# A change to a kernel

A Trainium2 kernel in raw Bass for eight cores. Each change is traced through the code before it is run; then its result is given, and at the end why.

## The inputs

From the reference program:

~~~python
kernel_name = 'mk_vit_tower_d2_tok_img256_r4_9b9c5b'
~~~

The reference program's inputs, by name, type and shape, before any split over the cores:

~~~text
x: float32 [64, 64, 64, 1]
L0_tok_p_w: float32 [32, 3]
L0_tok_p_b: float32 [32]
L0_tok_fw: float32 [4, 2, 32, 32, 12, 12, 2]
L0_tok_w1_w: float32 [4, 32, 32]
L0_tok_w1_b: float32 [4, 32]
L0_tok_w2_w: float32 [4, 32, 32]
L0_tok_w2_b: float32 [4, 32]
L0_tok_q1_w: float32 [4, 32]
L0_tok_q1_b: float32 [4]
L0_tok_q2_w: float32 [1, 4]
L0_tok_q2_b: float32 [1]
L0_attn_W_Q: float32 [64, 64]
L0_attn_W_K: float32 [64, 64]
L0_attn_W_V: float32 [64, 64]
L0_ffn_gate_w: float32 [64, 8]
L0_ffn_gate_b: float32 [8]
L0_ffn_W1: float32 [8, 64, 128]
L0_ffn_b1: float32 [8, 128]
L0_ffn_W2: float32 [8, 128, 64]
L0_ffn_b2: float32 [8, 64]
L1_attn_Wq: float32 [64, 64]
L1_attn_Wk: float32 [64, 64]
L1_attn_Wv: float32 [64, 64]
L1_attn_Wo: float32 [64, 64]
L1_ffn_router_w: float32 [8, 64]
L1_ffn_w1: float32 [8, 64, 64]
L1_ffn_b1: float32 [8, 64]
L1_ffn_w2: float32 [8, 64, 64]
L1_ffn_b2: float32 [8, 64]
~~~

## The kernel

This version passes the check below. Parts that the changes do not touch are left out, as marked.

~~~python
import concourse.bass as bass
from concourse import mybir
from contextlib import ExitStack
import numpy as np
CORES = 8
B, S, C, L, M, MID = 64 // CORES, 64, 32, 4, 12, 4
BH, BQ = 2, 4
KX, KY = 2 * M, M
K4, KXI = 4, 6
KX3, KXP = 3, 2
KYG, J4 = 3, 4
OG, O4, Y32 = 8, 4, 32
OP, O2, KYP = 16, 2, 16
COLS = B * S
SLAB = K4 * 2 * B * KXI
KSLAB = SLAB // K4
ROW = O4 * KY
J2, JP = 2, 2
KY_ORDER = [J4 * g + J2 * p + j for p in range(JP) for g in range(KYG) for j in range(J2)]
PAIRS = B // 2
PADDED = 64
LO = 64
D, E, TILES = 64, 8, 4
GT = TILES * 128
# ... lines 25 to 31 stand in the diff
PAD, HID = 4, 4
RING, Y_RING = 3, 4
GAMMA, THETA, EPS, MIN_SUM = 0.96875, 10000.0, 1e-5, 1e-12
T_SCALE, U_SCALE, F_SCALE, Q_SCALE = 4.0, 8.0, 8.0, 16.0
R_SCALE = T_SCALE * U_SCALE
G_SCALE = R_SCALE * F_SCALE
GS_SCALE, X_SCALE = 4.0, 8.0
H_SCALE = R_SCALE * Q_SCALE
FIRST = {"xT": (S, COLS), "first_y": (S, 2 * KY)}
# ... lines 41 to 47 stand in the diff
        "fwd_y_h": (128, 48), "fwd_y_l": (128, 48), "fwd_x_h": (128, 192), "fwd_x_l": (128, 192)}
W64 = {"wqk0": 128, "wqks0": 128, "wv0": 64, "gate_w0": E, "w1_0": E * 128, "wqk1": 128, "gate_w1": E, "w1_1": E * D}
W64_AT = {n: sum(list(W64.values())[:k]) for k, n in enumerate(W64)}
W64_N = sum(W64.values())
TOKEN = {"rope_cos": (128, D), "rope_sin": (128, D), "mask0": (128, 128), "mask1": (128, 128), "wv1_l": (64, 128), "wo1": (64, D),
         "gate_b": (128, E), "b1_0": (128, E), "b1_1": (128, E // 2)}
SPLIT = {"w64": (64, W64_N), "w2_0": (128, 512), "w2_1": (128, 512), "b2": (1, 2 * E * D)}
PACKS = {"first": FIRST, "fwd": FWD, "lift": LIFT, "rows": ROWS, "rest": REST, "half": HALF, "token": TOKEN, "split": SPLIT}
PADDED_PACKS = ("rows", "lift")
# ... lines 57 to 60 left out
def dft_constants():
    n = np.arange(S)
    kx = np.concatenate([np.arange(M), np.arange(S - M, S)])
    ky = np.arange(KY)
# ... lines 65 to 69 left out
    c4, s4 = cx.reshape(K4, KXI, S), sx.reshape(K4, KXI, S)
    fwd_x = np.zeros((BH, S, 2, K4, BH, 2, KXI))
# ... lines 72 to 97 left out
    dc_s = np.zeros((B, 2, KXI))
# ... lines 99 to 120 left out
def token_constants():
    n = np.arange(S)
    inv_freq = (1.0 / np.float32(THETA) ** (np.arange(0, D, 2, dtype=np.float32) / np.float32(D))).astype(np.float32)
    ang = (n.astype(np.float32)[:, None] * inv_freq[None, :]).astype(np.float64)
    cos = np.repeat(np.cos(ang).T, 2, axis=0)
    sin = np.repeat(np.sin(ang).T, 2, axis=0)
# ... lines 127 to 131 left out
    f = lambda a: np.ascontiguousarray(a, dtype=np.float32)
# ... lines 133 to 135 left out
def allocate(nc, ctx, d):
    f32, f16 = mybir.dt.float32, mybir.dt.float16
    sb = lambda n, s, t=f32: ctx.enter_context(nc.sbuf_tensor(n, s, t))
    t = Tiles()
    t.pack = {n: sb("pack_" + n, [128 if n in PADDED_PACKS else rows(p), columns(p)], f16 if n == "half" else f32) for n, p in PACKS.items() if n != "split"}
    t.c = {}
    def views(name, area):
        at = 0
        for n, (used, cols) in PACKS[name].items():
            t.c[n] = area[0:128 if name in PADDED_PACKS else used, at:at + cols]
            at += cols
    for n in t.pack:
# ... lines 148 to 154 stand in the diff
    t.y = sb("y_spectrum", [128, KYG, B, PADDED])
    t.ys = [sb(f"y_split_{i}", [128, PAIRS, C, KYP], f16) for i in "hl"]
    t.zeros = sb("zeros", [128, 1], f16)
    t.t1 = [sb(f"t1_{i}", [128, 2, 2, COLS], f16) for i in "hl"]
    t.r = [sb(f"r_{i}", [128, OG, 2, COLS], f16) for i in "hl"]
    t.gs = [sb(f"gs_{i}", [128, BQ, 2, KY, C], f16) for i in "hl"]
    t.q = [sb(f"q_{i}", [128, 2, OP, MID, Y32], f16) for i in "hl"]
    t.q_full = sb("q_full", [128, OP, MID, Y32])
    t.acc = sb("head_acc", [128, 2, COLS])
    t.g0 = sb("image_y_spectrum", [128, BQ, 2, KY])
    t.a_mid, t.a_rep = sb("q1_w2", [C, OP * L * MID]), sb("q1_w2_spread", [128, OP, L, MID])
    t.w_img, t.gl, t.g2, t.q2c = sb("w_image", [128, 1]), sb("grid_left", [3, 2, 128]), sb("grid_part", [128, 128]), sb("q2_spread", [128, Y32])
    t.tok = sb("tok", [128, TILES, D])
    flat = lambda a: a[:].rearrange("p a b c d -> p (a b c d)")
    area, used = flat(t.modes[0]), [0]
    def view(n, p=128):
        a = area[0:p, used[0]:used[0] + n]
        used[0] += n
# ... lines 173 to 175 left out
    area, used = flat(t.modes[1]), [0]
    t.prod = [view(GT).rearrange("p (t n) -> p t n", t=TILES) for _ in range(HID)]
    t.hid = view(HID * GT).rearrange("p (j n) -> p j n", j=HID)
    area, used = flat(t.s_bd), [0]
# ... lines 180 to 185 left out
    area, used = t.p[:].rearrange("p a b c -> p (a b c)"), [0]
    t.hid_h, t.hid_l = (view(HID * GT // 2).bitcast(f16).rearrange("p (j n) -> p j n", j=HID) for _ in "hl")
    t.g_full = [t.p[:].rearrange("p a b c -> p (a b c)")[:, n * BQ * 96:(n + 1) * BQ * 96].rearrange("p (n o) -> p n o", o=O4) for n in range(2)]
    t.ties = [sb(f"ties{i}", [128, TILES, PAD + E]) for i in range(3)]
    t.minus_half, t.warm = sb("minus_half", [128, ST]), sb("warm", [128, 1])
    t.w64_h, t.w64_l = sb("w64_h", [128, W64_N], f16), sb("w64_l", [128, W64_N], f16)
    t.w2_h, t.w2_l = (sb("w2_0" + i, [128, 512], f16) for i in "hl")
    t.wvo_h, t.wvo_l = sb("wvo_h", [128, D], f16), sb("wvo_l", [128, D], f16)
    t.b2hl = sb("b2hl", [33, 2, E * D], f16)
    t.ones = sb("ones33", [33, 128], f16)
    return t
def build_program(nc, d, out):
    f32 = mybir.dt.float32
    ALU, ACT, X_AXIS = mybir.AluOpType, mybir.ActivationFunctionType, mybir.AxisListType.X
    with ExitStack() as ctx:
        sem = lambda n: ctx.enter_context(nc.semaphore(n))
        t = allocate(nc, ctx, d)
        c = t.c
# ... lines 204 to 210 stand in the diff
        HID_BANKS, Y_BANKS = (T0, T1, U0), (U1, G0, G1, Q1)
        UNITS = L * OG
        SUMS = 5
        ld_first, ld_fwd, ld_lift, ld_rest, ld_half, ld_img = (sem(n + "_loaded") for n in ("first", "fwd", "lift", "rest", "half", "head_images"))
        ld_token, ld_split = sem("token_constants_loaded"), sem("token_weights_loaded")
        ld_modes = [[sem(f"mode_weights{i}_{g}_loaded") for g in range(KYG)] for i in range(2)]
        zeroed, bd_zeroed = sem("y_places_zeroed"), sem("block_diagonal_zeroed")
        warm, rows_zeroed, lift_zeroed = sem("zeros_to_multiply"), sem("bias_rows_zeroed"), sem("lift_rows_zeroed")
        g0_ps, g0_sb, e_ps, e_sb = sem("image_y_product"), sem("image_y_copied"), sem("image_xy_product"), sem("image_xy_copied")
        a_ps, a_sb, ar_ps, ar_sb = sem("q1_w2_product"), sem("q1_w2_copied"), sem("q1_w2_spread_product"), sem("q1_w2_spread_copied")
        bias_sum, head_w, head_ps, grid_ps, grid_sb = sem("bias_summed"), sem("head_weights_copied"), sem("head_weights_product"), sem("grid_product"), sem("grid_copied")
        q2_sb, acc_img, acc_rdy = sem("q2_spread_ready"), sem("head_image_weighted"), sem("head_start_ready")
# ... lines 223 to 229 stand in the diff
        w1_ps, y_high, y_low = sem("w1_product"), sem("y_high"), sem("y_low")
        t_ps, t_high, t_low = sem("t_product"), sem("t_high"), sem("t_low")
        u_ps, r_high, r_low = sem("u_product"), sem("r_high"), sem("r_low")
        g_ps, g_high, g_low = sem("g_product"), sem("g_high"), sem("g_low")
        g_full, gp_high, gp_low = sem("g_copied"), sem("g_high_by_pool"), sem("g_low_by_pool")
        q_ps, q_out = sem("q_product"), sem("q_sums_copied")
        head_sum, head_relu, f_ps, tok_rdy = sem("head_sum"), sem("head_relu"), sem("head_product"), sem("tokens_ready")
        tw_split, wvo_ps, wvo_sb = sem("token_weights_split"), sem("wvo_product"), sem("wvo_split")
        ts = {n: sem("token_" + n) for n in ("bn", "var", "dev", "rstd", "x", "tr", "xh", "xl", "qk", "rope", "q", "k", "v", "vc", "sc", "att", "ctx", "h", "lg", "lgc",
                                             "gate_step", "shifted", "tanh", "hid", "high", "low", "y", "prod", "pair", "sum", "memset")}
        stored = sem("output_stored")
        GROUPS = KYG * KX3
        def products_copied(eng, l, n):
            if n % 2 == 0:
                eng.wait_ge(p_act, l * 5 + n // 2 + 1)
            else:
# ... lines 246 to 251 stand in the diff
            return QB if l < L - 1 else GB
        def experts_of(n):
            return (E, D, 0) if n == 0 else (E // 2, 2 * D, E)
        with nc.Block() as block:
            @block.sync
            def _(sp):
                sp.dma_start(t.pack["first"][:], d["first"]).then_inc(ld_first, 16)
# ... lines 259 to 271 left out
                for l in range(2, L):
# ... lines 273 to 281 left out
            def _(pool):
# ... lines 283 to 303 left out
                def head_share(l):
                    for h in range(2):
                        pool.wait_ge(q_out, 2 * (l - 1) + h + 1)
                        pool.wait_ge(acc_rdy, 2 * l)
                        P.tensor_tensor(t.acc[:, h], t.acc[:, h], t.q_sum[:, h], ALU.add).then_inc(acc_rdy, 1)
# ... lines 309 to 314 left out
                for h in range(2):
# ... lines 316 to 318 left out
                    P.tensor_tensor(v, v, t.g2[:, None, S * h:S * h + S].broadcast_to((128, B, S)), ALU.add).then_inc(acc_rdy, 1)
# ... lines 320 to 348 left out
                def pair_sum(k):
                    pool.wait_ge(ts["prod"], k + 2)
                    a, b = weighted(t, 0, k), weighted(t, 0, k + 1)
                    P.tensor_tensor(a, a, b, ALU.add).then_inc(ts["pair"], 1)
# ... lines 353 to 365 left out
                for s in range(STREAMS):
                    pool.wait_ge(ts["rope"], 2 * (s + 1))
                    P.tensor_tensor(t.q_t[:, SC * s:SC * s + SC], t.rope_a[0:64, SC * s:SC * s + SC], t.rope_b[0:64, SC * s:SC * s + SC], ALU.add).then_inc(ts["q"], 1)
# ... lines 369 to 373 left out
                P.tensor_tensor(t.tok[:], t.tok[:], t.x, ALU.add).then_inc(ts["h"], 1)
                experts(1)
                for k in range(2):
                    pool.wait_ge(ts["prod"], E + k + 1)
                    P.tensor_tensor(t.prod[k][:, :, 0:D], t.prod[k][:, :, 0:D], t.prod[k][:, :, D:2 * D], ALU.add).then_inc(ts["pair"], 1)
                pool.wait_ge(ts["pair"], 5)
                P.tensor_tensor(t.prod[0][:, :, 0:D], t.prod[0][:, :, 0:D], t.prod[1][:, :, 0:D], ALU.add).then_inc(ts["pair"], 1)
                pool.wait_ge(ts["prod"], E + 3)
                P.tensor_tensor(t.prod[2][:, :, 0:D], t.prod[2][:, :, 0:D], t.prod[2][:, :, D:2 * D], ALU.add).then_inc(ts["pair"], 1)
            @block.tensor
            def _(pe):
                mm, tr = nc.tensor.matmul, nc.tensor.transpose
# ... lines 386 to 391 left out
                for q in range(BQ):
                    last = mm(T0[:, 2 * KY * q:2 * KY * (q + 1)], c["xT"][:, 128 * q:128 * q + 128], c["first_y"], start=True, stop=True)
                last.then_inc(g0_ps, 1)
                keep_warm(WARM_FIRST)
                pe.wait_ge(ld_fwd, 16)
                pe.wait_ge(g0_sb, 1)
                for q in range(BQ):
                    for k in range(2):
                        last = mm(slab(Q0, q)[0:KY], t.g0[:, q, k], c["fwd_x_f"][:, 96 * k:96 * k + 96], start=(k == 0), stop=(k == 1))
                last.then_inc(e_ps, 1)
                keep_warm(WARM_SECOND)
                def head_weights():
                    pe.wait_ge(ld_rest, 16)
                    for l in range(L):
                        last = mm(Q0[0:C, 384 + MID * l:384 + MID * l + MID], c["w2_c"][:, C * l:C * l + C], c["q1_t"], start=True, stop=True)
                    last.then_inc(a_ps, 1)
                    pe.wait_ge(bias_sum, 1)
                    mm(Q0[:, 0:1], c["q1a"], c["p0"], start=True, stop=True)
                    mm(Q0[0:3, 256:384], c["p12"], c["q1a"], start=True, stop=True).then_inc(head_ps, 1)
                def head_spread():
                    pe.wait_ge(a_sb, 1)
                    mm(Q0[:, 256:512], c["odd_even"], t.a_mid[:], start=True, stop=True).then_inc(ar_ps, 1)
                def head_grid():
                    pe.wait_ge(head_w, 2)
                    pe.wait_ge(ar_sb, 1)
                    for h in range(2):
                        last = mm(Q0[:, 128 + S * h:128 + S * h + S], t.gl[:, h], c["grid_r"], start=True, stop=True)
                    last.then_inc(grid_ps, 1)
                def lift(l, g):
                    if l == 0:
                        pe.wait_ge(e_sb, 1)
# ... lines 423 to 449 stand in the diff
                            for p in range(KXP):
                                o = MIX[g][x3][64 * p:64 * p + 64, 0:256].rearrange("p (c j o) -> p c j o", c=2, j=J4)
                                last = mm(o[:, :, j], t.s_bd[:, g, j, :, 2 * x3 + p], t.modes[l % 2][:, g, j, 2 * x3 + p], start=True, stop=True)
                        last.then_inc(mix_ps, 1)
                def to_channels(l, g, k):
                    for x3 in range(KX3):
                        products_copied(pe, l, g * KX3 + x3)
                    products_copied(pe, l, KX3 + g if k == 0 else 2 * KX3 + g)
                    for x3 in range(KX3):
                        last = tr((LEFT, RIGHT)[k][g][:, 128 * x3:128 * x3 + 128], t.p[:, g, x3, 128 * k:128 * k + 128], c["ident"])
                    last.then_inc(y_ps[k], 1)
                def w1_mix(l, q):
# ... lines 462 to 464 left out
                    for g in range(KYG):
                        for p in range(JP):
                            own = slice(64 * p, 64 * p + 64)
                            last = mm(w1_out(q)[:, :, p, J2 * g:J2 * g + J2], t.y[own, g, 2 * q:2 * q + 2].rearrange("p b n -> p (b n)"), c["w1_bd"][own, 64 * l:64 * l + 64],
                                      start=True, stop=(g + p > 0))
                            if g + p == 0:
                                mm(w1_out(q)[:, :, 0, 0], c["dc_y"][0:64], c["bias_rows"][0:64, C * (L + l):C * (L + l) + C], start=False, stop=True)
# ... lines 472 to 484 left out
                def u_product(l, n):
# ... lines 486 to 492 left out
                    for step, (a, b, k) in enumerate((a, b, k) for a, b in ((0, "h"), (0, "l"), (1, "h")) for k in range(2)):
                        if step == 4:
                            pe.wait_ge(t_low, l * OG // 2 + n // 2 + 1)
                        for i in range(2):
                            if step == 0 and n >= 2:
                                pe.wait_ge(r_low, 2 * (l * OG + n - 2) + i + 1)
                            own = slice(32 * (2 * (n % 2) + i), 32 * (2 * (n % 2) + i) + 32)
# ... lines 500 to 514 left out
                def q_product(l, n, pairs=(0, 1)):
                    first, final = n == 0 and l < L - 1, n == OG - 1 and l != L - 2
# ... lines 517 to 521 left out
                    pe.wait_ge(r_low, 2 * (l * OG + (n if l == L - 1 else OG - 1) + (0 if last_unit else 1)))
                    if last_unit:
                        pe.wait_ge(r_high, 2 * UNITS)
                    for i in pairs:
                        for step, (a, b) in enumerate(((0, 0), (0, 1), (1, 0))):
                            if last_unit and a == 1:
                                pe.wait_ge(r_low, 2 * (l * OG + n) + i + 1)
                            for h in range(2):
                                half = slice(64 * h, 64 * h + 64)
                                last = mm(QB[h], t.q[b][half, l % 2, 2 * n + i].rearrange("p m y -> p (m y)"), t.r[a][half, n, i],
                                          start=(first and i == 0 and step == 0), stop=(final and i == 1 and step == 2))
                    if 1 in pairs:
                        last.then_inc(q_ps, 1)
                def d_product(l, g):
                    pe.wait_ge(g_low, l * (OG - GP))
                    pe.wait_ge(gp_low, l * GP)
                    for q in range(BQ):
                        i = 0
                        for k in range(2):
                            for a, b in ((0, "h"), (1, "h"), (0, "l")):
                                last = mm(slab(LEFT[g], q), t.gs[a][:, q, k, J4 * g:J4 * g + J4].rearrange("p j o -> p (j o)"), c["fwd_x_" + b][:, 96 * k:96 * k + 96], start=(i == 0), stop=(i == 5))
                                i += 1
                    last.then_inc(d_ps, 1)
                for l in range(L):
                    share = iter([(n, h) for n in range(OG) for h in range(2)])
                    def fill(count):
                        for _ in range(count):
                            if l > 0:
                                n, h = next(share)
                                q_product(l - 1, n, (h,))
                            else:
                                keep_warm(WARM_FILL)
                    if l > 0:
                        fill(2)
                        for g in range(KYG):
# ... lines 557 to 567 stand in the diff
                        to_channels(l, g, k)
# ... lines 569 to 575 stand in the diff
                    for q in range(PAIRS):
# ... lines 577 to 583 stand in the diff
                    if l == 0:
                        head_grid()
# ... lines 586 to 592 stand in the diff
                            t_product(l, n // 2 + 1)
                        if n >= 1 and l < L - 1:
                            g_product(l, n - 1)
                        if n >= 1 and l == L - 1:
                            q_product(l, n - 1)
                    if l < L - 1:
                        g_product(l, OG - 1)
                q_product(L - 1, OG - 1)
                pe.wait_ge(q2_sb, 1)
                for s in range(STREAMS):
                    for h in range(2):
                        pe.wait_ge(head_relu, 2 * s + h + 1)
                        for k in range(ST):
                            last = mm(UB[s][:, D * k + Y32 * h:D * k + Y32 * h + Y32], t.acc[:, h, 128 * (ST * s + k):128 * (ST * s + k) + 128], t.q2c[:], start=True, stop=True)
# ... lines 607 to 610 left out
                def token_transposes(m):
                    for s in range(STREAMS):
                        pe.wait_ge(ts["x"], STREAMS * m + s + 1)
                        for k in range(ST):
                            last = tr(TB[s][0:64, 128 * k:128 * k + 128], t.x[:, ST * s + k], c["ident"])
                        last.then_inc(ts["tr"], 1)
                    keep_warm(WARM_SHORT)
                def attention(n):
                    token_transposes(2 * n)
                    for s in range(STREAMS):
                        pe.wait_ge(ts["xl"], STREAMS * 2 * n + s + 1)
                        xs = t.xs[:, SC * s:SC * s + SC]
                        for o, name in ((UB[s], f"wqk{n}"), (GB[s], "wqks0"))[:2 - n]:
                            mm(o[:, 0:SC], w(name, 0), xs, start=True, stop=False)
                            mm(o[:, 0:SC], w(name, 1), xs, start=False, stop=True).then_inc(ts["qk"], 1)
# ... lines 626 to 659 left out
                def experts(n):
                    H, W, base = experts_of(n)
                    def hidden(k):
# ... lines 663 to 665 left out
                        mm(HID_BANKS[k % RING], w(f"w1_{n}", 1, k * 128, (k + 1) * 128), t.xs, start=False, stop=True).then_inc(ts["hid"], 1)
# ... lines 667 to 700 left out
            def _(act):
                A = nc.scalar.activation
                cp = ACT.Copy
                act.wait_ge(lift_zeroed, 2)
                act.dma_start(t.d[KY:3 * KY, 0], d["grid_spec"]).then_inc(ld_lift, 16)
                act.dma_start(t.pack["lift"][0:3 * KY], d["lift"]).then_inc(ld_lift, 16)
# ... lines 707 to 709 left out
                A(t.g0[:].rearrange("p q k y -> p (q k y)"), T0[:, 0:BQ * 2 * KY], cp).then_inc(g0_sb, 1)
                act.wait_ge(e_ps, 1)
                A(t.d[0:KY, 0], Q0[0:KY, 0:SLAB], cp).then_inc(e_sb, 1)
                def t_high_part(l, p):
# ... lines 714 to 717 left out
                    A(t.t1[0][:, n % 2].rearrange("p k (b x) -> p k b x", x=S), T[:].rearrange("p (b k x) -> p k b x", k=2, x=S), cp).then_inc(t_high, 1)
                for l in range(L):
                    if l > 0:
                        if l > 1:
                            act.wait_ge(acc_rdy, 2 * l)
                        for g in (0, 2):
                            act.wait_ge(d_ps, (l - 1) * KYG + g + 1)
                            A(t.d[:, g], LEFT[g][:, 0:SLAB], cp, scale=1 / (GS_SCALE * X_SCALE)).then_inc(d_sb[g], 1)
# ... lines 726 to 734 stand in the diff
                    for g in range(KYG):
                        act.wait_ge(y_ps[0], l * KYG + g + 1)
                        if l == 0:
                            act.wait_ge(zeroed, 1)
                        A(t.y[:, g, :, 0:ROW].rearrange("p b (x n) -> p x b n", n=2 * K4), LEFT[g][:, 0:B * ROW].rearrange("p (x b n) -> p x b n", b=B, n=2 * K4), cp).then_inc(y_re, 1)
                    for q in range(PAIRS):
                        act.wait_ge(w1_ps, l * PAIRS + q + 1)
                        A(y_split(t, 0, q), w1_out(q), cp).then_inc(y_high, 1)
                    if l == 0:
                        act.wait_ge(ar_ps, 1)
                        A(t.a_rep[:].rearrange("p o l m -> p (o l m)"), Q0[:, 256:512], cp).then_inc(ar_sb, 1)
                    t_high_part(l, 0)
                    if 0 < l < L - 1:
                        act.wait_ge(q_ps, l * OG)
                        for h in range(2):
                            A(t.q_sum[:, h], QB[h], cp).then_inc(q_out, 1)
                    for n in range(OG + 1):
                        if n < OG:
                            for h in range(2):
# ... lines 754 to 756 left out
                                A(t.r[0][:, n, h], u_banks(l, n)[h], ACT.Relu).then_inc(r_high, 1)
                        if n % 2 == 0 and n // 2 + 1 < OG // 2:
                            t_high_part(l, n // 2 + 1)
                        if n >= 1 and l < L - 1:
                            act.wait_ge(g_ps, l * OG + n)
                            g = GB[(n - 1) % 2][:, 0:BQ * 96].rearrange("p (n o) -> p n o", o=O4)
                            if n - 1 < GP:
                                if n >= 3:
                                    act.wait_ge(gp_low, l * GP + n - 2)
                                A(t.g_full[(n - 1) % 2], g, cp, scale=GS_SCALE / G_SCALE).then_inc(g_full, 1)
                            else:
                                A(y_spectrum(t, 0, n - 1), g, cp, scale=GS_SCALE / G_SCALE).then_inc(g_high, 1)
                for s in range(STREAMS):
                    for h in range(2):
                        act.wait_ge(head_sum, 2 * s + h + 1)
                        part = t.acc[:, h, SC * s:SC * s + SC]
                        A(part, part, ACT.Relu).then_inc(head_relu, 1)
                act.wait_ge(tw_split, 13)
                A(t.warm[:], t.warm[:], ACT.Gelu)
                def high_part(m):
                    for s in range(STREAMS):
                        act.wait_ge(ts["tr"], STREAMS * m + s + 1)
                        A(t.xs[0:64, SC * s:SC * s + SC], TB[s][0:64, 0:SC], cp).then_inc(ts["xh"], 1)
                def experts(n):
                    H, _, base = experts_of(n)
                    for k in range(H):
# ... lines 783 to 790 left out
                        if k == 0:
                            act.wait_ge(ts["shifted"], n + 1)
                            A(t.prob, t.prob, ACT.Tanh, scale=0.5 / POWER).then_inc(ts["tanh"], 1)
                for n in range(2):
                    high_part(2 * n)
                    if n == 1:
                        for s in range(STREAMS):
                            act.wait_ge(ts["qk"], 2 * STREAMS + s + 1)
                            A(t.q_t[:, SC * s:SC * s + SC], UB[s][0:64, 0:SC], cp).then_inc(ts["q"], 1)
                    act.wait_ge(ts["v"], n + 1)
                    A(t.v, Q0[:, 0:TILES * D], cp).then_inc(ts["vc"], 1)
# ... lines 802 to 804 left out
            def _(dve):
                V = nc.vector
                V.memset(t.zeros[:], 0.0).then_inc(warm, 1)
                V.memset(t.d[:, 0], 0.0).then_inc(lift_zeroed, 1)
                V.memset(t.pack["lift"][:], 0.0).then_inc(lift_zeroed, 1)
# ... lines 810 to 813 left out
                def t_low_part(l, p):
                    n = l * OG // 2 + p
                    dve.wait_ge(t_high, n + 1)
                    V.tensor_tensor(t.t1[1][:, n % 2].rearrange("p k (b x) -> p k b x", x=S), T[:].rearrange("p (b k x) -> p k b x", k=2, x=S),
                                    t.t1[0][:, n % 2].rearrange("p k (b x) -> p k b x", x=S), ALU.subtract).then_inc(t_low, 1)
                for l in range(L):
                    if l > 0:
                        if l > 1:
# ... lines 822 to 840 stand in the diff
                        V.tensor_scalar(t.q2c[:], c["eye"], c["q2s"], 1.0 / (H_SCALE * Q_SCALE), ALU.mult, ALU.mult).then_inc(q2_sb, 1)
                    for n in range(1, GROUPS, 2):
                        dve.wait_ge(mix_ps, l * GROUPS + n + 1)
                        V.tensor_copy(t.p[:, n // KX3, n % KX3], MIX[n // KX3][n % KX3][:, 0:256]).then_inc(p_dve, 1)
                    for g in range(KYG):
                        y = t.y[:, g, :, 0:ROW].rearrange("p b (x c k) -> p x b c k", c=2, k=K4)
                        im = RIGHT[g][:, 0:B * ROW].rearrange("p (x b c k) -> p x b c k", b=B, c=2, k=K4)
                        dve.wait_ge(y_ps[1], l * KYG + g + 1)
                        dve.wait_ge(y_re, l * KYG + g + 1)
                        for k, sign in ((0, ALU.subtract), (1, ALU.add)):
                            V.tensor_tensor(y[:, :, :, k], y[:, :, :, k], im[:, :, :, 1 - k], sign).then_inc(y_sb, 1)
                        if l == 0 and g == KYG - 1:
# ... lines 853 to 856 left out
                            V.tensor_tensor(t.a_mid[:].rearrange("p (u n) -> p u n", u=OP), Q0[0:C, None, 384:384 + L * MID].broadcast_to((C, OP, L * MID)),
                                            c["own_pair"][:, :, None].broadcast_to((C, OP, L * MID)), ALU.mult).then_inc(a_sb, 1)
# ... lines 859 to 865 left out
                    if l == L - 1:
                        dve.wait_ge(wvo_ps, 1)
                        V.tensor_copy(t.wvo_h[:], G0[:, 0:D]).then_inc(wvo_sb, 1)
# ... lines 869 to 872 left out
                        V.tensor_tensor(t.wvo_l[0:64], G0[0:64, 0:D], t.wvo_h[0:64], ALU.subtract).then_inc(wvo_sb, 1)
# ... lines 874 to 885 left out
                dve.wait_ge(acc_rdy, 2 * (L - 1))
                for s in range(STREAMS):
                    for h in range(2):
                        part = t.acc[:, h, SC * s:SC * s + SC]
                        V.tensor_tensor(part, part, QB[h][:, SC * s:SC * s + SC], ALU.add).then_inc(head_sum, 1)
# ... lines 891 to 895 left out
                def layernorm(m):
                    for s in range(STREAMS):
                        part = slice(ST * s, ST * s + ST)
                        if m == 0:
                            dve.wait_ge(f_ps, s + 1)
                            V.tensor_scalar(t.tok[:, part].rearrange("p q y -> p (q y)"), UB[s][:, 0:ST * D], c["q2b"], None, ALU.add).then_inc(tok_rdy, 1)
                            dve.wait_ge(tok_rdy, s + 1)
                        elif m % 2:
                            n = m // 2
                            dve.wait_ge(ts["ctx"], STREAMS * n + s + 1)
                            V.tensor_tensor(t.tok[:, part], t.tok[:, part], GB[s][:, 0:ST * D].rearrange("p (t n) -> p t n", t=ST), ALU.add).then_inc(ts["h"], 1)
# ... lines 907 to 916 left out
                        V.tensor_scalar(t.var_eps[:, part, None], t.mv[:, part, 1:2], EPS, None, ALU.add).then_inc(ts["var"], 1)
# ... lines 918 to 926 left out
                def attention(n):
                    layernorm(2 * n)
                    for s in range(STREAMS):
                        part = slice(SC * s, SC * s + SC)
                        if n == 0:
# ... lines 932 to 936 left out
                            V.tensor_tensor(t.k_t[:, part], t.rope_a[64:128, part], t.rope_b[64:128, part], ALU.add).then_inc(ts["k"], 1)
# ... lines 938 to 1002 left out
                def add(n, k, after, tiles=slice(0, TILES)):
                    _, W, _ = experts_of(n)
                    dve.wait_ge(ts["prod"], after)
                    for i in range(W // D):
                        if sums[0]:
                            dve.wait_ge(ts["sum"], sums[0])
                        V.tensor_tensor(t.tok[:, tiles], t.tok[:, tiles], weighted(t, n, k)[:, tiles, D * i:D * i + D], ALU.add).then_inc(ts["sum"], 1)
# ... lines 1010 to 1026 left out
                add(0, 6, 7)
                weight(0, 7)
                add(0, 7, 8)
# ... lines 1030 to 1037 left out
                for i in range(2):
                    for s in range(STREAMS):
                        tiles = slice(ST * s, ST * s + ST)
                        dve.wait_ge(ts["sum"], SUMS + STREAMS * (i - 1) + s + 1 if i else SUMS)
                        V.tensor_tensor(t.tok[:, tiles], t.tok[:, tiles], t.prod[3][:, tiles, D * i:D * i + D], ALU.add).then_inc(ts["sum"], 1)
                for i, k in enumerate((0, 2)):
                    dve.wait_ge(ts["pair"], 6 + i)
                    dve.wait_ge(ts["sum"], SUMS + 2 * STREAMS + i)
                    V.tensor_tensor(t.tok[:], t.tok[:], t.prod[k][:, :, 0:D], ALU.add).then_inc(ts["sum"], 1)
def slab(bank, q):
    first = 4 * (q % 2) + q // 2
# ... lines 1049 to 1054 stand in the diff
    return t.prod[k % HID][:, :, D * (k // HID):D * (k // HID) + D] if n == 0 else t.prod[k]
def y_spectrum(t, half, n):
    return t.gs[half][:, :, :, :, O4 * n:O4 * n + O4].rearrange("p q k y o -> p (q k y) o")
def token_layout(g):
    f = lambda a: np.ascontiguousarray(a, dtype=np.float32)
    swap = np.arange(D).reshape(-1, 2)[:, ::-1].ravel()
    parts = {
# ... lines 1062 to 1064 left out
        "w1_0": g["L0_ffn_W1"].transpose(1, 0, 2).reshape(D, E * 128),
        "wqk1": np.concatenate([g["L1_attn_Wq"].T, g["L1_attn_Wk"].T], 1),
        "gate_w1": g["L1_ffn_router_w"].T, "w1_1": g["L1_ffn_w1"].transpose(1, 0, 2).reshape(D, E * D)}
    o = {"w64": f(np.concatenate([parts[n] for n in W64], 1))}
    o["wv1_l"] = f(np.tile(g["L1_attn_Wv"], (1, 2)))
    o["wo1"] = f(g["L1_attn_Wo"].T)
    o["gate_b"] = f(np.broadcast_to(g["L0_ffn_gate_b"][None], (128, E)))
    o["b1_0"] = f(g["L0_ffn_b1"].T)
    o["b1_1"] = f(g["L1_ffn_b1"].reshape(E // 2, 128).T)
    o["w2_0"] = f(g["L0_ffn_W2"].transpose(1, 0, 2).reshape(128, E * D))
    w2 = np.zeros((E // 2, 2, D, 2, D), np.float32)
    for k in range(2):
        w2[:, k, :, k] = g["L1_ffn_w2"].reshape(E // 2, 2, D, D)[:, k]
    o["w2_1"] = f(w2.transpose(1, 2, 0, 3, 4).reshape(128, E // 2 * 128))
    o["b2"] = f(np.concatenate([g["L0_ffn_b2"].reshape(1, -1), g["L1_ffn_b2"].reshape(1, -1)], 1))
    return o | token_constants()
def weight_layout(inp):
    p_w, p_b, fw = inp["L0_tok_p_w"], inp["L0_tok_p_b"], inp["L0_tok_fw"]
# ... lines 1083 to 1096 stand in the diff
    o["w_modes"] = np.ascontiguousarray(w.transpose(0, 1, 3, 4, 2, 5, 6).reshape(L * 128, KY * KXI * 64))
    o["q1a"] = np.repeat(np.concatenate([q1.T, q1b[None]]), Y32, axis=1)
    o["q1_t"], o["w2_c"] = q1.T, w2.transpose(1, 0, 2).reshape(C, L * C)
    p0 = np.zeros((33, 1), np.float32)
    p0[:32] = p_w[:, 0:1]
    p12 = np.zeros((33, 3), np.float32)
# ... lines 1103 to 1106 left out
    o["q2b"] = np.broadcast_to(q2b.reshape(1, 1), (128, 1))
    return o
def packed(name, arrays):
    parts = []
    for n, (used, cols) in PACKS[name].items():
        a = arrays[n]
        whole = np.zeros((rows(PACKS[name]), cols), a.dtype)
        whole[0:used] = a
        parts.append(whole)
    return np.ascontiguousarray(np.concatenate(parts, 1))
def kernel(**inputs):
# ... lines 1118 to 1124 left out
    for core in range(CORES):
        own = shared | {"xT": x[core].transpose(3, 0, 1, 2).reshape(S, COLS)}
# ... lines 1127 to 1134 left out
~~~

## The check

Each version is built for the chip and then run in the instruction-level simulator with its race detector on. The run must end, and the outputs must be finite and agree with the reference within bounds. A version can fail by a data race, a semaphore race, a deadlock, NaN or inf, wrong values, a read of memory that it has not written, or a refusal by the build. The simulator fills memory that was never written with NaN and refuses most reads of bytes that still belong to an earlier tile.

## Change 1, to the kernel above

~~~diff
--- before.py
+++ after.py
@@ -25,7 +25,7 @@
 STREAMS = 2
 ST = TILES // STREAMS
 SC = ST * 128
-WARM_START, WARM_FIRST, WARM_SECOND, WARM_FILL = 6, 1, 3, 1
+WARM_START, WARM_FIRST, WARM_SECOND, WARM_FILL, LIFT_FILL = 6, 1, 3, 1, 1
 WARM_SHORT, WARM_NORM, WARM_ADD, WARM_EXPERTS = 2, 8, 16, 1
 GP = 6
 POWER = 4
@@ -41,7 +41,7 @@
 FWD = {"fwd_x_f": (128, 192), "ident": (128, 128)}
 LIFT = {"lift": (3 * KY, KYG * 128)}
 ROWS = {"dc_s": (1, KSLAB), "dc_y": (1, 128), "bias_rows": (1, 2 * L * C)}
-REST = {"w2_bd": (128, 3 * 128), "w1_bd": (128, L * 64),
+REST = {"w2_r": (128, 3 * C), "w1_bd": (128, L * 64),
         "q1a": (33, 128), "p0": (33, 1), "p12": (33, 3), "bias_s": (32, 5), "grid_l": (3, 256), "grid_r": (3, S),
         "w2_c": (32, L * C), "q1_t": (32, MID), "odd_even": (32, 128), "own_pair": (32, OP), "eye": (128, Y32), "q2s": (128, 1), "q2b": (128, 1)}
 HALF = {"inv_x_h": (128, 128), "inv_x_l": (128, 128), "inv_y_h": (128, 256), "inv_y_l": (128, 256),
@@ -148,7 +148,7 @@
         views(n, t.pack[n])
     t.modes = [sb(f"mode_weights{i}", [128, KYG, J4, KXI, 64]) for i in range(2)]
     t.s_bd = sb("s_block_diagonal", [128, KYG, J4, 64, KXI])
-    t.s_acc = sb("s_spectrum", [KSLAB, KYG, J4, K4, C])
+    t.s_acc = sb("s_spectrum", [128, KYG, J4, KSLAB])
     t.d = sb("d_spectrum", [128, KYG, SLAB])
     t.q_sum = t.d[:].rearrange("p g n -> p (g n)")[:, 0:2 * COLS].rearrange("p (h n) -> p h n", h=2)
     t.p = sb("mode_products", [128, KYG, KX3, 256])
@@ -204,7 +204,7 @@
         T, U, G = (ctx.enter_context(nc.psum_tensor("bank_" + n, [128, 2 * COLS], f32)) for n in "tug")
         Q0, Q1 = (ctx.enter_context(nc.psum_tensor("bank_" + n, [128, COLS], f32)) for n in ("q0", "q1"))
         (T0, T1), (U0, U1), (G0, G1) = ((x[:, 0:COLS], x[:, COLS:2 * COLS]) for x in (T, U, G))
-        LEFT, RIGHT = (T0, T1, U0), (U1, G0, G1)
+        LEFT, RIGHT, LIFTED = (T0, T1, U0), (G0, G1, U1), (G, U, T)
         MIX = (RIGHT, LEFT, RIGHT)
         TB, UB, GB, QB = (T0, T1), (U0, U1), (G0, G1), (Q0[:], Q1[:])
         FULL = ((0, 1, 4, 6, 7), (0, 1, 2, 3))
@@ -223,7 +223,7 @@
         q_step, q_rdy = sem("q_full_step"), sem("q_split")
         d_ps, d_sb = sem("d_product"), [sem(f"d_copied{g}") for g in range(KYG)]
         w2_ps, s_add = sem("w2_product"), sem("s_added")
-        tr_ps, bd_act, bd_dve = sem("s_transposed"), sem("s_placed_by_act"), sem("s_placed_by_dve")
+        bd_act, bd_dve = sem("s_placed_by_act"), sem("s_placed_by_dve")
         mix_ps, p_act, p_dve = sem("modes_mixed"), sem("products_copied_by_act"), sem("products_copied_by_dve")
         y_ps, y_sb = [sem("products_transposed_" + k) for k in ("re", "im")], sem("y_combined")
         y_re = sem("y_real_weights")
@@ -246,6 +246,8 @@
                 eng.wait_ge(p_dve, l * 4 + n // 2 + 1)
         def w1_out(q):
             return (T, U, G)[q % 3][:].rearrange("p (j n) -> p j n", j=JP)[:, :, 0:C * KY // JP].rearrange("p j (o n) -> p o j n", o=C)
+        def lifted(g):
+            return LIFTED[g][:].rearrange("p (b n) -> p b n", b=2)[:, :, 0:2 * KSLAB].rearrange("p b (a n) -> p a b n", a=2)
         def u_banks(l, n):
             if n % 2 == 0:
                 return UB
@@ -423,27 +425,32 @@
                         pe.wait_ge(ld_lift, 48)
                     else:
                         pe.wait_ge(d_sb[g], l)
-                    for k in range(K4):
-                        spectrum = t.d[:, 0] if l == 0 else t.d[:, g]
-                        w = c["lift"][:, 128 * g:128 * g + 128] if l == 0 else c["w2_bd"][:, 128 * (l - 1):128 * l]
-                        o = RIGHT[g][0:KSLAB].rearrange("p (j k i) -> p j k i", j=J4, k=K4)
-                        last = mm(o[:, :, k], spectrum[:, KSLAB * k:KSLAB * k + KSLAB], w, start=True, stop=not (k == 0 and g == 0))
-                        if k == 0 and g == 0:
-                            last = mm(o[:, 0, 0], c["dc_s"], c["bias_rows"][:, C * l:C * l + C], start=False, stop=True)
+                        if g == 1:
+                            pe.wait_ge(d_sb[2], l)
+                    for a in range(2):
+                        for k in range(K4):
+                            for b in range(2):
+                                j = 2 * a + b
+                                own = slice(C * j, C * j + C)
+                                if l == 0:
+                                    w, spectrum = c["lift"][:, 128 * g + C * j:128 * g + C * j + C], t.d[:, 0, KSLAB * k:KSLAB * k + KSLAB]
+                                else:
+                                    w, spectrum = c["w2_r"][own, C * (l - 1):C * l], t.d[own, g, KSLAB * k:KSLAB * k + KSLAB]
+                                o = lifted(g)[C * k:C * k + C, a, b]
+                                first = j == 0 and k == 0 and g == 0
+                                last = mm(o, w, spectrum, start=True, stop=not first)
+                                if first:
+                                    mm(o, c["bias_rows"][0:32, C * l:C * l + C], c["dc_s"][0:32], start=False, stop=True)
                     last.then_inc(w2_ps, 1)
-                def transposes(l, g):
-                    pe.wait_ge(s_add, l * KYG + g + 1)
-                    for j in range(J4):
-                        last = tr(LEFT[g][:, KSLAB * j:KSLAB * j + KSLAB], t.s_acc[:, g, j].rearrange("p k i -> p (k i)"), c["ident"][0:KSLAB, 0:KSLAB])
-                    last.then_inc(tr_ps, 1)
                 def mix(l, g):
                     pe.wait_ge(bd_act, 2 * (l * KYG + g + 1))
                     pe.wait_ge(bd_dve, 2 * (l * KYG + g + 1))
                     pe.wait_ge(ld_modes[l % 2][g], 16 * (l // 2 + 1))
+                    if g == 1:
+                        pe.wait_ge(s_add, (l + 1) * KYG)
                     for x3 in range(KX3):
-                        if g == 1:
-                            pe.wait_ge(bd_act, 2 * (l * KYG + x3 + 1))
-                            pe.wait_ge(bd_dve, 2 * (l * KYG + x3 + 1))
+                        if g == 0 and x3 == 2:
+                            pe.wait_ge(s_add, l * KYG + 2)
                         if g == 2:
                             products_copied(pe, l, x3)
                         for j in range(J4):
@@ -557,11 +564,7 @@
                             d_product(l, g)
                     for g in range(KYG):
                         lift(l, g)
-                    transposes(l, 0)
-                    fill(2)
-                    transposes(l, 1)
-                    transposes(l, 2)
-                    fill(2)
+                    fill(LIFT_FILL)
                     for g in range(KYG):
                         mix(l, g)
                     for g, k in ((0, 0), (1, 0), (0, 1), (1, 1)):
@@ -569,7 +572,7 @@
                     for k in range(2):
                         to_channels(l, 2, k)
                     if l > 0:
-                        fill(3)
+                        fill(2)
                     if l == 0:
                         head_weights()
                         keep_warm(WARM_SECOND)
@@ -577,7 +580,7 @@
                         w1_mix(l, q)
                     if l == 0:
                         head_spread()
-                    fill(2)
+                    fill(5)
                     if l == 0:
                         pe.wait_ge(ld_half, 16)
                     t_product(l, 0)
@@ -586,7 +589,7 @@
                     if l == L - 1:
                         pe.wait_ge(ld_token, 16)
                         mm(G0[:, 0:D], c["wv1_l"], c["wo1"], start=True, stop=True).then_inc(wvo_ps, 1)
-                    fill(5)
+                    fill(6)
                     for n in range(OG):
                         u_product(l, n)
                         if n % 2 == 0 and n // 2 + 1 < OG // 2:
@@ -726,9 +729,9 @@
                     else:
                         act.wait_ge(bd_zeroed, 1)
                     for g in range(KYG):
-                        act.wait_ge(tr_ps, l * KYG + g + 1)
+                        act.wait_ge(s_add, l * KYG + g + 1)
                         for k in (0, 1):
-                            A(placed(t, g, k), LEFT[g][C * k:C * k + C, 0:J4 * KSLAB].rearrange("p (j n x) -> p j n x", j=J4, x=KXI), cp).then_inc(bd_act, 1)
+                            A(placed(t, g, k), spread(t, g, k), cp).then_inc(bd_act, 1)
                     for n in range(0, GROUPS, 2):
                         act.wait_ge(mix_ps, l * GROUPS + n + 1)
                         A(t.p[:, n // KX3, n % KX3], MIX[n // KX3][n % KX3][:, 0:256], cp).then_inc(p_act, 1)
@@ -822,19 +825,18 @@
                             dve.wait_ge(acc_rdy, 2 * l)
                         dve.wait_ge(d_ps, (l - 1) * KYG + 2)
                         V.tensor_scalar(t.d[:, 1], LEFT[1][:, 0:SLAB], 1 / (GS_SCALE * X_SCALE), None, ALU.mult).then_inc(d_sb[1], 1)
-                    for g in range(KYG):
-                        dve.wait_ge(w2_ps, l * KYG + g + 1)
-                        v = t.s_acc[:, g].rearrange("p j k i -> p (j k i)")
-                        if l == 0:
-                            V.tensor_copy(v, RIGHT[g][0:KSLAB, :]).then_inc(s_add, 1)
-                        else:
-                            V.tensor_tensor(v, v, RIGHT[g][0:KSLAB, :], ALU.add).then_inc(s_add, 1)
                     if l == 0:
                         dve.wait_ge(bd_zeroed, 1)
                     for g in range(KYG):
-                        dve.wait_ge(tr_ps, l * KYG + g + 1)
+                        dve.wait_ge(w2_ps, l * KYG + g + 1)
+                        v = t.s_acc[:, g].rearrange("p (a b) n -> p a b n", a=2)
+                        if l == 0:
+                            V.tensor_copy(v, lifted(g)).then_inc(s_add, 1)
+                        else:
+                            V.tensor_tensor(v, v, lifted(g), ALU.add).then_inc(s_add, 1)
+                        dve.wait_ge(s_add, l * KYG + g + 1)
                         for k in (2, 3):
-                            V.tensor_copy(placed(t, g, k), LEFT[g][C * k:C * k + C, 0:J4 * KSLAB].rearrange("p (j n x) -> p j n x", j=J4, x=KXI)).then_inc(bd_dve, 1)
+                            V.tensor_copy(placed(t, g, k), spread(t, g, k)).then_inc(bd_dve, 1)
                     if l == 0:
                         dve.wait_ge(ld_rest, 16)
                         V.tensor_reduce(c["p12"][0:32, 2:3], c["bias_s"], X_AXIS, ALU.add).then_inc(bias_sum, 1)
@@ -1049,6 +1051,8 @@
     return bank[:, 0:SLAB].rearrange("p (k b n) -> p k b n", k=K4, b=B)[:, :, first:first + 3:2]
 def placed(t, g, k):
     return t.s_bd[C * k:C * k + C, g].rearrange("p j (n k) x -> p j n k x", k=K4)[:, :, :, k]
+def spread(t, g, k):
+    return t.s_acc[C * k:C * k + C, g].rearrange("p j (n x) -> p j n x", x=KXI)
 def y_split(t, half, q):
     return t.ys[half][:, q, :, 0:KY].rearrange("p o (j n) -> p o j n", j=JP)
 def weighted(t, n, k):
@@ -1083,14 +1087,14 @@
     w1, b1, w2, b2 = inp["L0_tok_w1_w"], inp["L0_tok_w1_b"], inp["L0_tok_w2_w"], inp["L0_tok_w2_b"]
     q1, q1b, q2, q2b = inp["L0_tok_q1_w"], inp["L0_tok_q1_b"], inp["L0_tok_q2_w"], inp["L0_tok_q2_b"]
     o = dft_constants() | token_layout(inp)
-    w2_bd, w1_bd = np.zeros((J4, C, L - 1, J4, C), np.float32), np.zeros((J4, C, L, C, J2), np.float32)
+    w1_bd = np.zeros((J4, C, L, C, J2), np.float32)
     lift = np.zeros((3, KYG, J4, KYG, J4, C), np.float32)
     for j in range(J4):
-        w2_bd[j, :, :, j] = w2[:L - 1].transpose(2, 0, 1)
         w1_bd[j, :, :, :, j % J2] = w1.transpose(2, 0, 1)
         for g in range(KYG):
             lift[:, g, j, g, j] = p_w.T
-    o["w2_bd"], o["w1_bd"], o["lift"] = w2_bd.reshape(128, -1), w1_bd.reshape(128, -1), lift.reshape(3 * KY, KYG * 128)
+    o["w2_r"] = np.tile(w2[:L - 1].transpose(2, 0, 1).reshape(C, -1), (J4, 1))
+    o["w1_bd"], o["lift"] = w1_bd.reshape(128, -1), lift.reshape(3 * KY, KYG * 128)
     o["bias_rows"] = np.concatenate([p_b.reshape(1, -1), b2[:L - 1].reshape(1, -1), b1.reshape(1, -1)], 1)
     o["bias_s"] = np.concatenate([p_b[None], b2]).T
     w = fw.transpose(0, 1, 4, 2, 5, 6, 3).reshape(L, K4, KXI, C, KY, 2, C)
~~~

### Trace

**Step 1. Hunks, in order.**
- Constants: `LIFT_FILL` = 1 is added.
- `REST`: `w2_bd` (128×384) becomes `w2_r` (128×96).
- `t.s_acc`: from [96, 3,4,4,32] to [128, 3,4,96].
- Banks: `RIGHT` goes from (U1,G0,G1) to (G0,G1,U1). `LIFTED` = (G,U,T) is new, and `MIX` follows `RIGHT`.
- Semaphores: `tr_ps` is removed.
- `lifted(g)` is a [128,2,2,96] view over a two-bank tensor.
- `lift` swaps its operands and issues 16 matmuls per g plus a bias. `transposes` is removed. `mix` gets `s_add` waits.
- Fill counts change around mix, w1 and u.
- ACT and DVE place from `s_acc` through `spread`. DVE merges its add and place loops.
- Host: `w2_r` is built by tiling.

**Step 2. Shapes and layout.** KSLAB = 384/4 = 96. `lifted(g)` splits 1024 columns into b=2 of 512, keeps 0:192, and splits those into a=2 of 96. `lifted(g)[32k:32k+32, a, b]` is therefore 32 partitions × 96 columns in bank b at column 96a. The matmul has stationary `w` [K,32] and moving `spectrum` [K,96], giving [32,96], as needed. `v = t.s_acc[:, g].rearrange("p (a b) n -> p a b n", a=2)` is [128,2,2,96], and j = 2a+b agrees with `j = 2 * a + b`. The old result after its transpose was (k c) on partitions with j, 96 free; the new `s_acc` has that layout directly. `spread` splits 96 into n=16, x=6, the shape of `placed` (64 = 16·4). Each partition now holds 1152 floats instead of 1536, so space shrinks. The layout agrees.

**Step 3. Host weights.** `w2[:L-1].transpose(2,0,1)` is [in,l,out]; reshaped to [32,96] and tiled four times it gives [128,96]. `c["w2_r"][own, C*(l-1):C*l]` is [in,out] of layer l-1 at partitions 32j, beside `t.d[own, g, ...]`. The old diagonal block held the same numbers. PE waited on `ld_rest` in `head_weights` at l=0, before the l=1 read. For l=0, `c["lift"][:, 128g+32j : +32]` is column block (g,j), with 128 partitions on both operands.

**Step 4. Bias.** `mm(o, c["bias_rows"][0:32, ...], c["dc_s"][0:32], start=False, stop=True)` has K=32, M=32, N=96. Both come from the padded rows pack, whose name `rows_zeroed` and allocation at 128 partitions indicate zeros below row 0; the zeroing line is left out, but the old matmul read all 128 rows. Can another `start` clear the bits between the two? The bias matmul is issued immediately after the j=0, k=0, g=0 one. The later start in bank 0, quadrant 0 is j=2, k=0, which clears bits and not data. `last` is reassigned up to j=3, k=3, so `w2_ps` comes from the final matmul.

**Step 5. May lift write its banks?** g=0 writes G. `d_product` has already waited on `g_low` and `gp_low`, so the previous layer's G readers are done, and `d_product` itself uses T0, T1, U0. g=1 writes U0 and U1; U0 holds the g=2 result of `d_product`, and the new `if g == 1: pe.wait_ge(d_sb[2], l)` covers it. g=2 writes T0 and T1, covered by the `d_sb[0]` and `d_sb[1]` waits already passed. At l=0, T0 was copied before `e_ps` through `g0_sb`. Could the waits lock? All three `d_product` calls precede the lifts, and ACT copies g=0 and 2 while DVE copies g=1, each needing only `d_ps` and, for l > 1, `acc_rdy`.

**Step 6. mix against the readers of lifted.** mix 0 writes G0, G1, U1. `bd_dve` ≥ 2(3l+1) follows DVE's add for g=0, which read G, since `dve.wait_ge(s_add, l * KYG + g + 1)` stands between. U1 at x3=2 waits for `s_add` ≥ 3l+2, so U has been read. mix 1 writes T0, T1, U0 after `s_add` ≥ 3(l+1), so T has been read. mix 2 writes G0, G1, U1 after `products_copied(pe, l, x3)`. The removed per-x3 `bd` waits protected LEFT from the placement reads; placement now reads SBUF.

**Step 7. Later users of RIGHT.** `to_channels` k=1 writes RIGHT[g] after product 6+g, which sat in `MIX[2][g]` = RIGHT[g], so the new order stays consistent. `w1_mix` now writes U over LEFT[2] and RIGHT[2], and G over RIGHT[0] and RIGHT[1]. Its waits are left out; it reads `t.y` for every g, hence it needs every combine done, and these, with the ACT copies of LEFT that they wait for, read all six banks.

**Step 8. s_acc and s_bd ordering.** At l=0 `tensor_copy` writes all 128 partitions before any read. ACT waits on `s_add` for the same g. For l+1, DVE's rewrite follows `w2_ps`, which PE issues after mix l waited on all `bd_act` and `bd_dve`; this orders ACT's reads before it, and mix's reads of `s_bd` before the next placing. `s_add` has one incrementer. The add takes one PSUM input, and a read across two banks is legal according to the Trainium skill's errata page. DVE now waits on `bd_zeroed` before its first add; the zeroing line is left out, and ACT also waited for it before placing.

**Step 9. Fill counts.** `share` holds 16 items. Old: 2+2+2+3+2+5 = 16. New: 2+1+2+5+6 = 16. No exhaustion occurs, and every q product is issued before `u_product`. Cumulative counts are never earlier than before (3 against 6, 5 against 9, 10 against 11), so no q product runs ahead of its operands more than it did. ACT's `q_ps` wait of l·OG comes after `t_high_part(l, 0)`, whose product PE issues before `fill(6)`; PE then completes the fills. No cycle appears here.

**Step 10. Row tiles sharing a bank.** For l>0, j=0 and j=2 are different 32-row tiles and both write bank 0; j=1 and j=3 share bank 1. The Trainium skill's PSUM page warns that two writes from different row tiles into one bank × quadrant at once collide. Does it occur? Order within g is a, k, b: issue 0 is (j=0,k=0), issue 1 is (j=1,k=0), up to issue 7; then issue 8 is (j=2,k=0). The same bank and quadrant recur eight matmuls apart, while adjacent ones differ in bank or quadrant. The printed lines place no wait there. Matmuls start and complete in program order, but different tiles may overlap, and whether 96-column fp32 matmuls issued eight apart still overlap is not settled by the page: with about 4 ns between packed starts they could, with the 25 ns floor less plainly so. This stays an open risk on l=1..3. At l=0 all rows are used, so no such pair exists apart from the bias, which uses the same row 0 sub-array.

**Step 11. Weighing.** Banks, waits, shapes and fill totals all hold. The remaining fault candidate is the row-tile sharing, possible but not certain, and spread over quadrants by the loop order. The riskiest new access otherwise is mix 0 into U1, closed by `pe.wait_ge(s_add, l * KYG + 2)`. The forecast is a pass, with a bank conflict as the main alternative.

Verdict before the run: it passes the check (chance of passing: 75 in 100).

### Result

The version failed with a data race.

~~~text
PsumBankConflict: PSUM bank conflict (core 0): PE WRITE(bank_g) and the earlier PE WRITE(bank_g) both use PSUM bank 4, partitions 0-31, and nothing orders them: the earlier instruction is PE instruction #683 and engine PE is only synchronized with PE instructions through #633. PSUM collision: two Tensor Engine matmuls from different row tiles (stationary operands at SBUF partitions 0 and 64, tiling mode 32x32) write the same PSUM bank quadrant (partitions 0-31 and 0-31) without ordering. The PE array runs different row tiles of one tiling mode concurrently; on trn2 this is NRT error 1004 (PSUM_COLLISION) at 4 or more fp32 columns per matmul and silently wrong sums at 1-2 columns.
Prior Instruction I-1104 :  PE Matmult out=[dt.float32@bank_g_set:[[1024, 32], [1, 96]]] in=[dt.float32@pack_rows_set:[[480, 32], [1, 96]], dt.float32@pack_rows_set+256:[[480, 32], [1, 32]]] start_tensor_calc=False stop_tensor_calc=True tile_size=(32, 32) tile_position=(0, 0) 
Current Instruction I-1112 :  PE Matmult out=[dt.float32@bank_g_set+96:[[1024, 32], [1, 96]]] in=[dt.float32@d_spectrum_set+73728:[[1152, 32], [1, 96]], dt.float32@pack_rest_set+71616:[[1119, 32], [1, 32]]] start_tensor_calc=True stop_tensor_calc=True tile_size=(32, 32) tile_position=(64, 0) 
~~~

## Trying a fix

Step 10 found this. PE #683, the l=1 bias matmul at `tile_position=(0, 0)`, precedes I-1112, the j=2, k=0 matmul at `(64, 0)`; both write bank 4, partitions 0-31. PE is synchronized only through #633. Each lift needs a completion wait between a=0 and a=1, covering j=1/j=3 too.

~~~diff
--- before.py
+++ after.py
@@ -225,4 +225,5 @@
         w2_ps, s_add = sem("w2_product"), sem("s_added")
         bd_act, bd_dve = sem("s_placed_by_act"), sem("s_placed_by_dve")
+        w2_half = sem("w2_half_product")
         mix_ps, p_act, p_dve = sem("modes_mixed"), sem("products_copied_by_act"), sem("products_copied_by_dve")
         y_ps, y_sb = [sem("products_transposed_" + k) for k in ("re", "im")], sem("y_combined")
@@ -429,4 +430,7 @@
                             pe.wait_ge(d_sb[2], l)
                     for a in range(2):
+                        if l > 0 and a == 1:
+                            last.then_inc(w2_half, 1)
+                            pe.wait_ge(w2_half, (l - 1) * KYG + g + 1)
                         for k in range(K4):
                             for b in range(2):
~~~

The increment sits on the k=3, b=1 matmul, the last of a=0. Matmuls complete in program order, so the wait covers all eight products and the bias before j=2 or j=3 writes. Counts run 1 to 9 over l=1..3, with one incrementer issued before each wait, so no deadlock follows. One semaphore replaces the removed `tr_ps`. The main remaining risk is a second fault in mix or the reordered RIGHT banks, hidden because the run stopped at l=1. Chance of passing: 86 in 100.

The patched version passed the check.

The run confirms that `w2_half` closes the reported pair and that no second fault followed in the simulator; the patched version was not run on a chip. It cures the fault and keeps the new layout, giving up overlap between a=0 and a=1 within one g. "Each lift needs" is too wide: at l=0 the lift matmuls take all 128 rows, and the patch rightly skips them. The l=0 bias keeps 32 rows.

## Why change 1 failed

The Trainium skill's PSUM page gives the deciding rule: software must order writes from different row tiles of one tiling mode into one bank × quadrant. Before the change, `w2_bd` was block diagonal and each lift product read all 128 rows, so there was a single row tile and queue order was enough. A chip is exposed too: the page measured error 1004 from 4 columns up, and here there are 96.

The trace in hindsight. Step 10 named the right banks, quadrant and row tiles, and noted "The printed lines place no wait there". It then treated the case as a timing estimate ("not settled by the page"), and step 11 said "Banks, waits, shapes and fill totals all hold". A distance in issue order cannot stand for a completion wait, however the timing comes out.

The printed code follows this elsewhere: `w1_out(q)[:, :, p, ...]` gives each 64-row half p its own bank, and `q_product` sends half h to `QB[h]`. From l=1 on, the new lift instead has four row tiles for two banks.

Step 10's numbering also left out the bias matmul, so at g=0 the matmul for j=2, k=0 is the tenth issued, eight after the bias. Its remark on the l=0 bias did not note that 32 rows there stand beside 128-row lifts; the patched version keeps that and passed.

To carry over. When a matmul is split into row tiles of fewer than 128 rows, list each output's bank and quadrant by row tile. Two writes from different row tiles of one tiling mode into the same bank and quadrant need a completion wait or an explicit drain between them, or must go to separate banks or quadrants; a gap in issue order does not count as a wait.
